# A change to a kernel

A Trainium2 kernel in Tile for eight cores. Each change is traced through the code before it is run; then its result is given, and at the end why.

## The inputs

From the reference program:

~~~python
kernel_name = 'mk_recurrent_d2_jaxref_r8_484435'
~~~

The reference program's inputs, by name, type and shape, before any split over the cores:

~~~text
L0_attn_x: bfloat16 [16, 256, 128]
L0_attn_W_qkv: bfloat16 [128, 384]
L0_attn_W_out: bfloat16 [128, 128]
L0_ffn_wg: bfloat16 [128, 8]
L0_ffn_W1: bfloat16 [8, 128, 512]
L0_ffn_b1: bfloat16 [8, 512]
L0_ffn_W2: bfloat16 [8, 512, 128]
L0_ffn_b2: bfloat16 [8, 128]
L1_attn_Wq: bfloat16 [128, 128]
L1_attn_Wk: bfloat16 [128, 128]
L1_attn_Wv: bfloat16 [128, 128]
L1_attn_Wo: bfloat16 [128, 128]
L1_attn_bo: bfloat16 [128]
L1_attn_denom_bias: bfloat16 [1, 16, 1, 1]
L1_ffn_cn_w1: bfloat16 [128, 128]
L1_ffn_cn_b1: bfloat16 [128]
L1_ffn_cn_w2: bfloat16 [128, 64]
L1_ffn_cn_b2: bfloat16 [64]
L1_ffn_cn_w3: bfloat16 [64, 32]
L1_ffn_cn_b3: bfloat16 [32]
L1_ffn_cn_w4: bfloat16 [32, 1]
L1_ffn_cn_b4: bfloat16 [1]
L1_ffn_gc_w1: bfloat16 [128, 64]
L1_ffn_gc_b1: bfloat16 [64]
L1_ffn_gc_w2: bfloat16 [64, 32]
L1_ffn_gc_b2: bfloat16 [32]
L1_ffn_gc_w3: bfloat16 [32, 1]
L1_ffn_gc_b3: bfloat16 [1]
L1_ffn_adaptive_range: bfloat16 [1]
~~~

## The kernel

This version passes the check below.

~~~python
import numpy as np
import ml_dtypes
from concourse import mybir
import concourse.bass as bass
BF = mybir.dt.bfloat16
F32 = mybir.dt.float32
FR = mybir.dt.float32r
A = mybir.AluOpType
ACT = mybir.ActivationFunctionType
X = mybir.AxisListType.X
NEG = -1e30
def input_shard_spec():
    return {"L0_attn_x": (("core_a", "core_b", "hbm"), None, None)}
def _tables():
    bf = ml_dtypes.bfloat16
    i = np.arange(128)
    m0 = np.where((i[None] <= i[:, None]) & (i[None] > i[:, None] - 32), 0.0, NEG)
    m1 = np.where(i[None] <= i[:, None], 0.0, NEG)
    def rows(m):
        return np.tile(m.reshape(4, 32, 128).transpose(1, 0, 2).reshape(32, 512), (4, 1))
    r = np.arange(32)
    atp = np.tile(np.where((i[None] >= 96) & (i[None] - 96 > r[:, None]), 0.0, NEG), (4, 1))
    i32 = np.tile(np.eye(32), (4, 1))
    rr, ch = i % 32, i // 32
    le, gt = r[:, None] <= rr[None], r[:, None] > rr[None]
    ma = np.where(ch % 2 == 0, le, gt)
    mb1 = np.where(ch % 2 == 1, le, gt)
    mb0 = mb1 & (ch != 0)
    ma, mb0, mb1 = [np.tile(np.where(m, 0.0, NEG), (4, 1)) for m in (ma, mb0, mb1)]
    eye = np.eye(128)
    ust = (i[:, None] < i[None]).astype(float)
    ones = np.ones((128, 128))
    lsel = np.zeros((128, 4, 128))
    for g in range(4):
        for j in range(4):
            lsel[32 * g + 8 * j, j] = 1
            lsel[32 * g + 8 * j + 1, j] = 1
    tm = np.zeros((128, 128))
    tm[:, 0:32] = eye[:, 64:96]
    tm[:, 32:64] = -eye[:, 96:128]
    tm[:, 64:96] = -eye[:, 0:32]
    tm[:, 96:128] = eye[:, 32:64]
    parts = dict(eye=eye, i32=i32, ma=ma, mb0=mb0, mb1=mb1, atp=atp, lsel=lsel.reshape(128, 512), at0=rows(m0),
                 ust=ust, ones=ones, tm=tm, as1=rows(m1.T), at1=rows(m1))
    off, o = {}, 0
    for k, v in parts.items():
        off[k] = (o, o + v.shape[1])
        o += v.shape[1]
    big = np.concatenate(list(parts.values()), 1).astype(bf)
    p = np.arange(128)
    jm = ((p[:, None] % 32) // 8 == np.arange(4)[None]).astype(np.float32)
    desc = np.tile((8.0 - np.arange(8))[None], (128, 1))
    small = np.concatenate([jm, jm * 8 ** -0.5, desc], 1).astype(np.float32)
    lt = (np.arange(8)[None] < np.arange(8)[:, None]).astype(np.float32)
    return big, off, small, lt
def kernel(tc, ins, outs):
    nc = tc.nc
    big, off, small, ltn = _tables()
    bigd = nc.inline_tensor(big)
    smalld = nc.inline_tensor(small)
    ltd = nc.inline_tensor(ltn)
    ET = mybir.EngineType
    pid = nc.sync.partition_id()
    with tc.tile_pool(name="c", bufs=1) as cp, tc.tile_pool(name="w", bufs=2) as wp, \
            tc.tile_pool(name="ps", bufs=1, space=bass.MemoryType.PSUM) as pp, \
            tc.manual_schedule(engines={ET.PE, ET.Activation, ET.DVE, ET.Pool, ET.SP}):
        nc.scalar.preload_act_table_set("natural_log_exp_and_others")
        x = cp.tile([128, 4, 128], BF, name="x")
        nc.sync.dma_start(x[:], ins["L0_attn_x"].rearrange("b t d -> (b t) d").rearrange("(n p) d -> p n d", p=128))
        wqkv = cp.tile([128, 384], BF, name="wqkv")
        nc.scalar.dma_start(wqkv[:], ins["L0_attn_W_qkv"][:, :])
        cb = cp.tile([128, big.shape[1]], BF, name="cb")
        NE = off["as1"][0]
        nc.sync.dma_start(cb[:, 0:NE], bigd[:, 0:NE])
        sm = cp.tile([128, 16], F32, name="sm")
        nc.scalar.dma_start(sm[:], smalld[:, :])
        wgb = cp.tile([128, 8], BF, name="wgb")
        nc.scalar.dma_start(wgb[:], ins["L0_ffn_wg"][:, :])
        C = {k: cb[:, a:b] for k, (a, b) in off.items()}
        jm = sm[:, 0:4]
        desc = sm[:, 8:16]
        wout = cp.tile([128, 128], BF, name="wout")
        nc.scalar.dma_start(wout[:], ins["L0_attn_W_out"][:, :])
        lt = cp.tile([128, 8], F32, name="lt")
        nc.sync.dma_start(lt[:], ltd[bass.ds(pid, 1), :].partition_broadcast(128))
        w1 = cp.tile([128, 8, 512], BF, name="w1")
        nc.sync.dma_start(w1[:], ins["L0_ffn_W1"].rearrange("e d f -> d e f"))
        b1r = cp.tile([8, 512], BF, name="b1r")
        nc.sync.dma_start(b1r[:], ins["L0_ffn_b1"][:, :])
        w2 = cp.tile([128, 8, 4, 128], BF, name="w2")
        nc.sync.dma_start(w2[:], ins["L0_ffn_W2"].rearrange("e (f c) d -> f e c d", c=4))
        b2r = cp.tile([1, 1024], BF, name="b2r")
        nc.sync.dma_start(b2r[:], ins["L0_ffn_b2"].rearrange("e d -> (e d)").unsqueeze(0))
        nc.sync.dma_start(cb[:, NE:], bigd[:, NE:])
        w4 = {}
        for n in ("Wk", "Wq", "Wv", "Wo"):
            w4[n] = cp.tile([128, 128], BF, name="l1" + n)
            nc.sync.dma_start(w4[n][:], ins["L1_attn_" + n][:, :])
        bo = cp.tile([1, 128], BF, name="bo")
        nc.sync.dma_start(bo[:], ins["L1_attn_bo"][:].unsqueeze(0))
        db = cp.tile([128, 16], BF, name="db")
        nc.sync.dma_start(db[:], ins["L1_attn_denom_bias"].rearrange("a h b c -> (a b c) h").partition_broadcast(128))
        cw = {}
        bcols = cp.tile([128, 16], BF, name="bcols")
        nc.gpsimd.memset(bcols[:], 0.0)
        bidx = {}
        for pre, dims in (("cn", [(128, 128), (128, 64), (64, 32), (32, 1)]), ("gc", [(128, 64), (64, 32), (32, 1)])):
            for li, (a, b) in enumerate(dims):
                nm = f"{pre}_w{li + 1}"
                t = cp.tile([a, b], BF, name=nm)
                nc.sync.dma_start(t[:], ins["L1_ffn_" + nm][:, :])
                cw[nm] = t
                bn = f"{pre}_b{li + 1}"
                ci = len(bidx)
                bidx[bn] = ci
                src = ins["L1_ffn_" + bn][:]
                if b == 1:
                    nc.sync.dma_start(bcols[:, ci:ci + 1], src.unsqueeze(0).partition_broadcast(128))
                else:
                    nc.sync.dma_start(bcols[0:b, ci:ci + 1], src.unsqueeze(1))
        nc.sync.dma_start(bcols[:, 7:8], ins["L1_ffn_adaptive_range"][:].unsqueeze(0).partition_broadcast(128))
        epsc = cp.tile([128, 1], F32, name="epsc")
        nc.gpsimd.memset(epsc[:], 1e-5)
        wqr = cp.tile([128, 256], FR, name="wqr")
        nc.gpsimd.tensor_copy(wqr[:], wqkv[:, 0:256])
        eyef = cp.tile([128, 128], F32, name="eyef")
        nc.gpsimd.tensor_copy(eyef[:], C["eye"])
        qE = cp.tile([128, 4, 192], FR, name="qE")
        qF = cp.tile([128, 2, 18, 32], FR, name="qF")
        nc.gpsimd.memset(qE[:, :, 64:128].bitcast(F32), 0.0)
        nc.gpsimd.memset(qF[:, :, 0:1, :].bitcast(F32), 0.0)
        for i in range(3):
            nc.gpsimd.memset(qF[:, :, 5 * i + 3:5 * i + 6, :].bitcast(F32), 0.0)
        nmz = []
        for i in range(4):
            z = cp.tile([128, 128], BF, name=f"nm_{i}")
            nc.gpsimd.memset(z[:], 0.0)
            nmz.append(z)
        va0 = cp.tile([128, 4, 16, 9], BF, name="va0")
        nc.gpsimd.memset(va0[:, :, :, 8:9], 1.0)
        va1 = cp.tile([128, 4, 16, 9], BF, name="va1")
        nc.gpsimd.memset(va1[:, :, :, 8:9], 1.0)
        wgf = cp.tile([128, 8], F32, name="wgf")
        nc.gpsimd.tensor_copy(wgf[:], wgb[:])
        ptp = []
        for i in range(2):
            z = cp.tile([128, 16, 128], BF, name=f"ptp{i}")
            nc.gpsimd.memset(z[:].rearrange("p a b -> p (a b)").bitcast(F32), 0.0)
            ptp.append(z)
        def PS(tag, dt=F32, shape=(128, 512), bufs=1):
            return pp.tile(list(shape), dt, name=tag, bufs=bufs)
        def MM():
            return PS("mm")
        def MMB():
            return pp.tile([128, 1024], BF, name="mm", bufs=1)
        mm = nc.tensor.matmul
        B32 = lambda ap: ap.unsqueeze(1).broadcast_to([32, 4, 32])
        i32 = C["i32"]
        def merge(*lanes):
            flat = []
            for lane in lanes:
                f = []
                for ops, fin in lane:
                    for i, o in enumerate(ops):
                        f.append((o, fin if i == len(ops) - 1 else None))
                flat.append(f)
            n = max(len(f) for f in flat)
            pos = [0] * len(flat)
            for i in range(n):
                for k, f in enumerate(flat):
                    while pos[k] < len(f) and pos[k] * n <= i * len(f):
                        o, fin = f[pos[k]]
                        pos[k] += 1
                        o()
                        if fin:
                            fin()
        def layernorm(src, dst, pfx, act):
            st = cp.tile([128, 4, 6], F32, name=pfx + "st")
            mv = cp.tile([128, 4, 2], F32, name=pfx + "mv")
            rs = cp.tile([128, 4], F32, name=pfx + "rs")
            for t in range(4):
                nc.vector.bn_stats(st[:, t, :], src[:, t, :])
            for t in range(4):
                nc.vector.bn_aggr(mv[:, t, :], st[:, t, :])
            nc.scalar.activation(rs[:], mv[:, :, 1], ACT.Ln, bias=epsc[:])
            nc.scalar.activation(rs[:], rs[:], ACT.Exp, scale=-0.5)
            for t in range(4):
                nc.vector.tensor_scalar(dst[:, t, :], src[:, t, :], mv[:, t, 0:1], rs[:, t:t + 1], A.subtract, A.mult)
        def st_task(L, t, kb, kind, g, km, q, nmT, pt, tag="ST", bufs=3):
            G = slice(32 * g, 32 * g + 32)
            tp = (32 * g, 0)
            nq = 32 if kind == "p" else 128
            h = {}
            def sv():
                if "s" not in h:
                    h["s"] = PS(tag, bufs=bufs)
                return h["s"][:, 0:4 * nq].rearrange("p (j k) -> p j k", j=4)
            def qj(j):
                mm(sv()[:, j, :], lhsT=km[G, j, kb * 128:kb * 128 + 128], rhs=q(G, t, nq), start=(j == 0), stop=False, tile_position=tp, skip_group_check=True)
            def mk(c):
                if kind == "p":
                    mm(sv(), lhsT=C["atp"][G, :], rhs=B32(i32[G, :]), start=False, stop=False, tile_position=tp, skip_group_check=True)
                else:
                    mm(sv()[:, :, 32 * c:32 * c + 32], lhsT=C[f"at{L}"][G, c * 128:(c + 1) * 128], rhs=B32(i32[G, :]), start=False, stop=False, tile_position=tp, skip_group_check=True)
            def nj(j):
                mm(sv()[:, j, :], lhsT=C["lsel"][G, j * 128:(j + 1) * 128], rhs=nmT[G, 0:nq], start=False, stop=(j == 3), tile_position=tp, skip_group_check=True)
            ops = [(lambda j=j: qj(j)) for j in range(4)]
            ops += [(lambda c=c: mk(c)) for c in range({"p": 1, "d": 4, "f": 0}[kind])]
            ops += [(lambda j=j: nj(j)) for j in range(4)]
            def fin():
                nc.scalar.activation(pt[:, 4 * g:4 * g + 4, 0:nq], sv(), ACT.Exp)
            return ops, fin
        def nm_T(nm):
            nt = MMB()
            nc.tensor.transpose(nt[:, 0:128], nm[:], C["eye"])
            nmT = wp.tile([128, 128], BF, name="nmT", bufs=4)
            nc.vector.tensor_copy(nmT[:], nt[:, 0:128])
            return nmT
        def pv_phase(t, pts, va, edb, oT):
            pv = PS("pv", shape=(128, 16, 9))
            for h in range(16):
                for bi, (pt, kb) in enumerate(pts):
                    mm(pv[:, h, :], lhsT=pt[:, h, :], rhs=va[:, kb, h, :], start=(bi == 0), stop=(bi == len(pts) - 1))
            rc = wp.tile([128, 16], F32, name="rc")
            if edb is not None:
                nc.vector.tensor_tensor(rc[:], pv[:, :, 8], edb[:], A.add)
                nc.vector.reciprocal(rc[:], rc[:])
            else:
                nc.vector.reciprocal(rc[:], pv[:, :, 8])
            o = wp.tile([128, 16, 8], BF, name="o")
            nc.vector.tensor_tensor(o[:], pv[:, :, 0:8], rc[:].unsqueeze(2).broadcast_to([128, 16, 8]), A.mult)
            def tail():
                ot = MMB()
                nc.tensor.transpose(ot[:, 0:128], o[:].rearrange("p h d -> p (h d)"), C["eye"])
                nc.scalar.activation(oT[:, t * 128:t * 128 + 128], ot[:, 0:128], ACT.Copy)
            return tail
        xn = cp.tile([128, 4, 128], F32, name="xn")
        layernorm(x, xn, "a", True)
        xf = cp.tile([128, 512], F32, name="xf")
        xr = cp.tile([128, 512], FR, name="xr")
        xb = cp.tile([128, 512], BF, name="xb")
        tps = PS("ST", bufs=3)
        for t in range(4):
            nc.tensor.transpose(tps[:, t * 128:(t + 1) * 128], xn[:, t, :], eyef[:])
        nc.vector.tensor_copy(xr[:], tps[:])
        nc.scalar.activation(xf[:], tps[:], ACT.Copy)
        nc.gpsimd.tensor_copy(xb[:], xf[:])
        km0 = cp.tile([128, 4, 512], FR, name="km0")
        kp = PS("ST", bufs=3)
        mm(kp[:], lhsT=wqr[:, 128:256], rhs=xr[:], start=True, stop=True)
        qp = PS("ST", bufs=3)
        mm(qp[:], lhsT=wqr[:, 0:128], rhs=xr[:], start=True, stop=True)
        SC = 8 ** -0.5
        for j in (0, 1):
            nc.vector.tensor_scalar(km0[:, j, :], kp[:], jm[:, j:j + 1], None, A.mult)
        for j in (2, 3):
            nc.scalar.activation(km0[:, j, :], kp[:], ACT.Copy, scale=jm[:, j:j + 1])
        nc.scalar.activation(qE[:].rearrange("p t (u k) -> p t u k", k=64)[:, :, 0:3:2, :], qp[:].rearrange("p (t u k) -> p t u k", u=2, k=64), ACT.Copy, scale=SC)
        qpb = qp[:].rearrange("p (b c k) -> p b c k", b=2, k=32)
        for i in range(3):
            nc.vector.tensor_scalar(qF[:, :, 5 * i + 1:5 * i + 3, :], qpb[:, :, 2 * i + 1:2 * i + 3, :], SC, None, A.mult)
        nc.vector.tensor_scalar(qF[:, :, 16:17, :], qpb[:, :, 7:8, :], SC, None, A.mult)
        mx0 = cp.tile([128, 4, 16], F32, name="mx0")
        def s0_task(b, g):
            G = slice(32 * g, 32 * g + 32)
            tp = (32 * g, 0)
            h = {}
            def out(tl, ab):
                if "s" not in h:
                    h["s"] = PS("S", bufs=3)
                return h["s"][:].rearrange("p (t j a k) -> p t j a k", t=2, j=4, a=2)[:, tl, :, ab, :]
            def op(tl, ab, lhsT, rhs, st, sp):
                mm(out(tl, ab), lhsT=lhsT, rhs=rhs, start=st, stop=sp, tile_position=tp, skip_group_check=True)
            ops = []
            for tl in range(2):
                t = 2 * b + tl
                K = lambda c: km0[G, :, b * 256 + c * 32:b * 256 + c * 32 + 32]
                F = lambda p0: qF[G, b, p0:p0 + 4, :]
                c0 = 4 * tl
                seq = [(0, qE[G, t, 0:128], K(c0)), (0, qE[G, t, 64:192], K(c0 + 2)), (0, C["ma"][G, :], B32(i32[G, :])),
                       (1, F(10 * tl), K(c0 + 1)), (1, F(10 * tl + 3), K(c0 + 3))]
                if tl:
                    seq.append((1, F(7), K(3)))
                seq.append((1, C[f"mb{tl}"][G, :], B32(i32[G, :])))
                for ab in range(2):
                    ss = [z for z in seq if z[0] == ab]
                    for i, z in enumerate(ss):
                        ops.append(lambda tl=tl, z=z, st=(i == 0), sp=(i == len(ss) - 1): op(tl, z[0], z[1], z[2], st, sp))
            def fin():
                nc.vector.tensor_reduce(mx0[:, 2 * b:2 * b + 2, 4 * g:4 * g + 4], h["s"][:].rearrange("p (t j k) -> p t j k", t=2, j=4), X, A.max)
            return ops, fin
        def nm0(t):
            nc.vector.tensor_scalar(nmz[t][:].rearrange("p (h e) -> p h e", e=8)[:, :, 0], mx0[:, t, :], -1.0, None, A.mult)
            return nm_T(nmz[t])
        q0 = lambda G, t, nq: qE[G, t, 0:32] if nq == 32 else qE[G, t, :].rearrange("p (u k) -> p u k", k=64)[:, 0:3:2, :]
        oT0 = cp.tile([128, 512], BF, name="oT0")
        merge([s0_task(0, 0), s0_task(0, 2)], [s0_task(0, 1), s0_task(0, 3)])
        vp = PS("ST", bufs=3)
        for t in range(4):
            mm(vp[:, t * 128:(t + 1) * 128], lhsT=xb[:, t * 128:(t + 1) * 128], rhs=wqkv[:, 256:384], start=True, stop=True)
        nc.scalar.activation(va0[:, :, :, 0:8], vp[:].rearrange("p (t h d) -> p t h d", t=4, h=16), ACT.Copy)
        lg = PS("pv", shape=(128, 4, 8))
        for t in range(4):
            mm(lg[:, t, :], lhsT=xf[:, t * 128:(t + 1) * 128], rhs=wgf[:], start=True, stop=True)
        nmT = {0: nm0(0), 1: nm0(1)}
        lgs = cp.tile([128, 4, 8], F32, name="lgs")
        nc.vector.tensor_copy(lgs[:], lg[:])
        pt = {t: wp.tile([128, 16, 128], BF, name="pt", bufs=4) for t in (0,)}
        ST = lambda t, g: st_task(0, t, t, "d", g, km0, q0, nmT[t], pt[t])
        STp = lambda t, g: st_task(0, t, t - 1, "p", g, km0, q0, nmT[t], ptp[t // 2])
        merge([s0_task(1, g) for g in range(4)], [ST(0, g) for g in (2, 3, 0, 1)])
        lmx = cp.tile([128, 4], F32, name="lmx")
        nc.vector.tensor_reduce(lmx[:], lgs[:], X, A.max)
        lb = lmx[:].unsqueeze(2).broadcast_to([128, 4, 8])
        nc.vector.tensor_tensor(lgs[:], lgs[:], lb, A.subtract)
        oh = cp.tile([128, 4, 8], F32, name="oh")
        db8 = desc.unsqueeze(1).broadcast_to([128, 4, 8])
        nc.vector.scalar_tensor_tensor(oh[:], lgs[:], 0.0, db8, A.is_ge, A.mult)
        nc.vector.tensor_reduce(lmx[:], oh[:], X, A.max)
        nc.vector.tensor_tensor(oh[:], lb, db8, A.is_equal)
        ohb = cp.tile([128, 4, 8], BF, name="ohb")
        nc.vector.tensor_copy(ohb[:], oh[:])
        pt[1] = wp.tile([128, 16, 128], BF, name="pt", bufs=4)
        merge([ST(1, 0), ST(1, 2)], [ST(1, 1), ST(1, 3)])
        le = cp.tile([128, 4, 8], F32, name="le")
        nc.scalar.activation(le[:], lgs[:], ACT.Exp)
        tail = pv_phase(0, [(pt[0], 0)], va0, None, oT0)
        merge([STp(1, 0), STp(1, 2)], [STp(1, 1), STp(1, 3)])
        rkp = MM()[:, 0:40].rearrange("p (t e) -> p t e", e=8)
        for t in range(5):
            for u in range(t):
                mm(rkp[:, t, :], lhsT=C["ones"], rhs=ohb[:, u, :], start=(u == 0), stop=(t == 4 and u == 3))
            if t < 4:
                mm(rkp[:, t, :], lhsT=C["ust"], rhs=ohb[:, t, :], start=(t == 0), stop=True)
        rk = cp.tile([128, 5, 8], F32, name="rk")
        nc.vector.tensor_copy(rk[:], rkp)
        every = cp.tile([128, 8, 8], F32, name="every")
        with tc.collective(replica_groups=[list(range(8))], shared_outs=[every[:]], sems=1) as cc:
            (recv,) = cc.sems
            cc.remote_dma_broadcast_einops(every[:], rk[:, 4, :], remote_sem=recv, repeat="R p f -> S p R f")
            cc.wait_inc(recv, 16, acquire=[every[:]])
        nmT[2] = nm0(2)
        nmT[3] = nm0(3)
        tail()
        pt[2] = wp.tile([128, 16, 128], BF, name="pt", bufs=4)
        merge([ST(2, 0), ST(2, 2)], [ST(2, 1), ST(2, 3)])
        tail = pv_phase(1, [(pt[1], 1), (ptp[0], 0)], va0, None, oT0)
        pt[3] = wp.tile([128, 16, 128], BF, name="pt", bufs=4)
        merge([ST(3, 0), ST(3, 2)], [ST(3, 1), ST(3, 3)])
        tail()
        tail = pv_phase(2, [(pt[2], 2)], va0, None, oT0)
        merge([STp(3, 0), STp(3, 2)], [STp(3, 1), STp(3, 3)])
        tail()
        tail = pv_phase(3, [(pt[3], 3), (ptp[1], 2)], va0, None, oT0)
        comb = cp.tile([128, 4], F32, name="comb")
        nc.vector.tensor_reduce(comb[:], le[:], X, A.add)
        nc.vector.reciprocal(comb[:], comb[:])
        base = cp.tile([128, 8], F32, name="base")
        ev2 = cp.tile([128, 8, 8], F32, name="ev2")
        nc.vector.tensor_tensor(ev2[:], every[:], lt[:].unsqueeze(2).broadcast_to([128, 8, 8]), A.mult)
        nc.vector.tensor_reduce(base[:], ev2[:].rearrange("p r e -> p e r"), X, A.add)
        vm = cp.tile([128, 4, 8], F32, name="vm")
        nc.vector.tensor_tensor(vm[:], rk[:, 0:4, :], base[:].unsqueeze(1).broadcast_to([128, 4, 8]), A.add)
        nc.vector.scalar_tensor_tensor(vm[:], vm[:], 640.5, oh[:], A.is_lt, A.mult)
        nc.vector.tensor_tensor(vm[:], vm[:], comb[:].unsqueeze(2).broadcast_to([128, 4, 8]), A.mult)
        b1p = MMB()
        for c in range(4):
            nc.tensor.transpose(b1p[:, 8 * c:8 * c + 8], b1r[:, c:512:4], C["eye"][0:8, 0:8])
        b1c = cp.tile([128, 4, 8], F32, name="b1c")
        nc.vector.tensor_copy(b1c[:], b1p[:, 0:32].rearrange("p (c e) -> p c e", e=8))
        acc = cp.tile([128, 4, 128], F32, name="acc")
        nc.gpsimd.memset(acc[:], 0.0)
        def moe_h(e):
            hts = []
            for c in range(4):
                hp = PS("ST", bufs=3)
                mm(hp[:], lhsT=w1[:, e, c:512:4], rhs=xb[:], start=True, stop=True)
                h = wp.tile([128, 512], BF, name=f"h{c}", bufs=2)
                nc.scalar.activation(h[:], hp[:], ACT.Gelu, bias=b1c[:, c, e:e + 1])
                hts.append(h)
            return hts
        def moe_y(e, hts):
            yp = PS("S", bufs=3)
            for t in range(4):
                ys = yp[:, t * 128:(t + 1) * 128]
                for c in range(4):
                    mm(ys, lhsT=hts[c][:, t * 128:(t + 1) * 128], rhs=w2[:, e, c, :], start=(c == 0), stop=False)
                mm(ys, lhsT=C["ones"][0:1, :], rhs=b2r[0:1, e * 128:(e + 1) * 128], start=False, stop=True)
                nc.vector.scalar_tensor_tensor(acc[:, t, :], ys, vm[:, t, e:e + 1], acc[:, t, :], A.mult, A.add)
        s0 = cp.tile([128, 4, 128], F32, name="s0")
        bc = cp.tile([128, 16], F32, name="bc")
        wT = {}
        prev = moe_h(0)
        tail()
        sp = MM()
        for t in range(4):
            mm(sp[:, t * 128:(t + 1) * 128], lhsT=oT0[:, t * 128:(t + 1) * 128], rhs=wout[:], start=True, stop=True)
        nc.vector.tensor_scalar(s0[:].rearrange("p a b -> p (a b)"), sp[:], 0.5, None, A.mult)
        for e in range(1, 9):
            nxt = moe_h(e) if e < 8 else None
            moe_y(e - 1, prev)
            prev = nxt
            if e == 3:
                for n in ("Wq", "Wk", "Wv", "Wo"):
                    wtp = MMB()
                    nc.tensor.transpose(wtp[:, 0:128], w4[n][:], C["eye"])
                    wT[n] = cp.tile([128, 128], FR if n in ("Wq", "Wk") else BF, name="T" + n)
                    nc.vector.tensor_copy(wT[n][:], wtp[:, 0:128])
            if e == 5:
                nc.vector.tensor_copy(bc[:], bcols[:])
                for dst, srcn, f in ((8, bidx["cn_b4"], .5), (9, bidx["gc_b3"], .5), (10, 7, .3), (11, 7, .7)):
                    nc.vector.tensor_scalar(bc[:, dst:dst + 1], bc[:, srcn:srcn + 1], f, None, A.mult)
        th = cp.tile([128, 4, 128], F32, name="th")
        nc.scalar.activation(th[:], acc[:], ACT.Tanh, scale=0.5)
        nc.vector.scalar_tensor_tensor(th[:], th[:], 1.0, acc[:], A.add, A.mult)
        nc.vector.tensor_tensor(th[:], th[:], s0[:], A.mult)
        x1 = cp.tile([128, 4, 128], F32, name="x1")
        nc.vector.tensor_tensor(x1[:], th[:], x[:], A.add)
        nc.scalar.preload_act_table_set("natural_log_exp_and_others")
        edb = cp.tile([128, 16], F32, name="edb")
        nc.scalar.activation(edb[:], db[:], ACT.Exp)
        xn1 = cp.tile([128, 4, 128], F32, name="xn1")
        layernorm(x1, xn1, "b", True)
        xr1 = cp.tile([128, 512], FR, name="xr1")
        xb1 = cp.tile([128, 512], BF, name="xb1")
        tps = PS("ST", bufs=3)
        for t in range(4):
            nc.tensor.transpose(tps[:, t * 128:(t + 1) * 128], xn1[:, t, :], eyef[:])
        nc.vector.tensor_copy(xr1[:], tps[:])
        nc.scalar.activation(xb1[:], tps[:], ACT.Copy)
        km1 = cp.tile([128, 4, 512], FR, name="km1")
        qT1 = cp.tile([128, 512], FR, name="qT1")
        kp = PS("ST", bufs=3)
        mm(kp[:], lhsT=wT["Wk"][:], rhs=xr1[:], start=True, stop=True)
        qp = PS("ST", bufs=3)
        mm(qp[:], lhsT=wT["Wq"][:], rhs=xr1[:], start=True, stop=True)
        for j in (0, 1):
            nc.vector.tensor_scalar(km1[:, j, :], kp[:], jm[:, j:j + 1], None, A.mult)
        for j in (2, 3):
            nc.scalar.activation(km1[:, j, :], kp[:], ACT.Copy, scale=jm[:, j:j + 1])
        nc.vector.tensor_scalar(qT1[:], qp[:], SC, None, A.mult)
        q1 = lambda G, t, nq: qT1[G, t * 128:t * 128 + nq]
        mx1 = cp.tile([128, 4, 2, 16], F32, name="mx1")
        oT1 = cp.tile([128, 512], BF, name="oT1")
        def s1_tasks(t):
            kbs = [(t, "d")] + ([(t - 1, "f")] if t % 2 else [])
            r = []
            for bi, (kb, kind) in enumerate(kbs):
                for g in range(4):
                    def mk(bi=bi, kb=kb, kind=kind, g=g):
                        G = slice(32 * g, 32 * g + 32)
                        tp = (32 * g, 0)
                        h = {}
                        def first():
                            h["s"] = PS("S", bufs=3)
                            mm(h["s"][:].rearrange("p (j k) -> p j k", j=4), lhsT=qT1[G, t * 128:(t + 1) * 128], rhs=km1[G, :, kb * 128:(kb + 1) * 128],
                               start=True, stop=(kind == "f"), tile_position=tp, skip_group_check=True)
                        def msk(c):
                            mm(h["s"][:].rearrange("p (j k) -> p j k", j=4)[:, :, 32 * c:32 * c + 32], lhsT=C["as1"][G, c * 128:(c + 1) * 128],
                               rhs=B32(i32[G, :]), start=False, stop=(c == 3), tile_position=tp, skip_group_check=True)
                        def fin():
                            nc.vector.tensor_reduce(mx1[:, t, bi, 4 * g:4 * g + 4], h["s"][:].rearrange("p (j k) -> p j k", j=4), X, A.max)
                        return [first] + ([(lambda c=c: msk(c)) for c in range(4)] if kind == "d" else []), fin
                    r.append(mk())
            return r
        def nm1(t):
            if t % 2:
                nc.vector.tensor_tensor(mx1[:, t, 0, :], mx1[:, t, 0, :], mx1[:, t, 1, :], A.max)
            hv = nmz[t][:].rearrange("p (h e) -> p h e", e=8)
            nc.vector.tensor_scalar(hv[:, :, 0], mx1[:, t, 0, :], -1.0, None, A.mult)
            nc.vector.scalar_tensor_tensor(hv[:, :, 1], mx1[:, t, 0, :], -1.0, hv[:, :, 0], A.mult, A.subtract)
            return nm_T(nmz[t])
        def st1_tasks(t, gs=(2, 3, 0, 1)):
            kbs = [(t, "d")] + ([(t - 1, "f")] if t % 2 else [])
            pts = [(wp.tile([128, 16, 128], BF, name="pt", bufs=4), kb) for kb, _ in kbs]
            return [st_task(1, t, kb, kind, g, km1, q1, nmT1[t], pts[bi][0]) for bi, (kb, kind) in enumerate(kbs) for g in gs], pts
        order = (0, 1, 3, 2)
        nmT1 = {}
        s = s1_tasks(0)
        merge(s[0::2], s[1::2])
        vp = PS("ST", bufs=3)
        for t in range(4):
            mm(vp[:, t * 128:(t + 1) * 128], lhsT=xb1[:, t * 128:(t + 1) * 128], rhs=wT["Wv"][:], start=True, stop=True)
        nc.scalar.activation(va1[:, :, :, 0:8], vp[:].rearrange("p (t h d) -> p t h d", t=4, h=16), ACT.Copy)
        tail = None
        pending = None
        for i, t in enumerate(order):
            nmT1[t] = nm1(t)
            sts, pts = st1_tasks(t)
            lanes = [sts]
            if i < 3:
                lanes.append(s1_tasks(order[i + 1]))
                merge(*lanes)
            else:
                merge(sts[0::2], sts[1::2])
            if pending:
                pending()
            tl = pv_phase(t, pts, va1, edb, oT1)
            pending = tl
        pending()
        s1 = cp.tile([128, 4, 128], F32, name="s1")
        sp = MM()
        for t in range(4):
            mm(sp[:, t * 128:(t + 1) * 128], lhsT=oT1[:, t * 128:(t + 1) * 128], rhs=wT["Wo"][:], start=True, stop=False)
            mm(sp[:, t * 128:(t + 1) * 128], lhsT=C["ones"][0:1, :], rhs=bo[:], start=False, stop=True)
        nc.scalar.activation(s1[:].rearrange("p a b -> p (a b)"), sp[:], ACT.Copy, scale=0.5)
        nc.scalar.preload_act_table_set("gelu_and_others")
        ctx = cp.tile([128, 2], F32, name="ctx")
        ctxb = cp.tile([128, 2], BF, name="ctxb")
        nc.vector.tensor_reduce(ctx[:], xr1[:].bitcast(F32).rearrange("p (b t) -> p b t", b=2), X, A.add)
        nc.vector.tensor_scalar(ctxb[:], ctx[:], 1.0 / 256, None, A.mult)
        g3b = cp.tile([32, 128], BF, name="g3b")
        nc.vector.tensor_copy(g3b[:], cw["gc_w3"][:].broadcast_to([32, 128]))
        c4b = cp.tile([32, 128], BF, name="c4b")
        nc.vector.tensor_copy(c4b[:], cw["cn_w4"][:].broadcast_to([32, 128]))
        cbb = cp.tile([128, 2], F32, name="cbb")
        def stage(w, cur, b, bias, width, func=ACT.Gelu, scale=1.0, dt=BF):
            p = PS("ST", bufs=3)
            mm(p[0:b, 0:width], lhsT=w, rhs=cur, start=True, stop=True)
            h = wp.tile([b, width], dt, name=f"fh{b}_{width}_{func == ACT.Tanh}", bufs=4)
            nc.scalar.activation(h[:], p[0:b, 0:width], func, bias=bc[0:b, bias:bias + 1], scale=scale)
            return h[:]
        h = stage(cw["gc_w1"][:], ctxb[:], 64, bidx["gc_b1"], 2)
        h = stage(cw["gc_w2"][:], h, 32, bidx["gc_b2"], 2)
        h = stage(g3b[:], h, 128, 9, 2, ACT.Tanh, 0.5, F32)
        nc.vector.tensor_scalar(cbb[:], h, bc[:, 11:12], 0.1, A.mult, A.add)
        tw = cp.tile([128, 512], BF, name="tw")
        tt0 = PS("S", bufs=3)
        mm(tt0[:], lhsT=C["tm"], rhs=xb1[:], start=True, stop=True)
        nc.vector.tensor_copy(tw[:], tt0[:])
        o = [xb1[:, 0:256], xb1[:, 256:512]]
        tv = [tw[:, 0:256], tw[:, 256:512]]
        W = 256
        for cyc in range(3):
            hh = list(o)
            for li, b in enumerate((128, 64, 32)):
                for k in range(2):
                    hh[k] = stage(cw[f"cn_w{li + 1}"][:], hh[k], b, bidx[f"cn_b{li + 1}"], W)
            for k in range(2):
                r = stage(c4b[:], hh[k], 128, 8, W, ACT.Tanh, 0.5)
                c = wp.tile([128, W], BF, name="cpl")
                nc.vector.tensor_scalar(c[:], r, bc[:, 10:11], cbb[:, k:k + 1], A.mult, A.add)
                ct = wp.tile([128, W], BF, name="ct")
                nc.vector.tensor_tensor(ct[:], c[:], tv[k], A.mult)
                on = wp.tile([128, W], BF, name="on", bufs=4)
                nc.vector.tensor_tensor(on[:], ct[:], o[k], A.add)
                if cyc < 2:
                    co = wp.tile([128, W], BF, name="co")
                    nc.vector.tensor_tensor(co[:], c[:], o[k], A.mult)
                    tn = wp.tile([128, W], BF, name="tn", bufs=4)
                    nc.vector.tensor_tensor(tn[:], tv[k], co[:], A.subtract)
                    tv[k] = tn[:]
                o[k] = on[:]
        mine = cp.tile([128, 4, 128], BF, name="mine")
        for k in range(2):
            sg = wp.tile([128, W], BF, name="sg")
            nc.scalar.activation(sg[:], o[k], ACT.Tanh, scale=0.5)
            gt = wp.tile([128, W], BF, name="gt")
            nc.vector.scalar_tensor_tensor(gt[:], sg[:], 1.0, o[k], A.add, A.mult)
            gp = pp.tile([128, 1024], BF, name="S", bufs=3)
            for t in range(2):
                nc.tensor.transpose(gp[:, t * 128:(t + 1) * 128], gt[:, t * 128:(t + 1) * 128], C["eye"])
            sg1 = wp.tile([128, 2, 128], F32, name="sg1")
            nc.vector.tensor_tensor(sg1[:], gp[:, 0:256].rearrange("p (a b) -> p a b", a=2), s1[:, 2 * k:2 * k + 2, :], A.mult)
            nc.vector.tensor_tensor(mine[:, 2 * k:2 * k + 2, :], sg1[:], x1[:, 2 * k:2 * k + 2, :], A.add)
        allo = cp.tile([128, 8, 512], BF, name="allo")
        with tc.collective(replica_groups=[list(range(8))], shared_outs=[allo[:]], sems=1) as cc:
            (recv,) = cc.sems
            cc.remote_dma_broadcast_einops(allo[:], mine[:].rearrange("p a b -> p (a b)"), remote_sem=recv, repeat="R p f -> S p R f")
            cc.wait_inc(recv, 16, acquire=[allo[:]])
        nc.sync.dma_start(outs[0].rearrange("b t d -> (b t) d").rearrange("(n p) d -> p n d", p=128),
                          allo[:].rearrange("p r (a b) -> p (r a) b", a=4))
~~~

## The check

Each version is built for the chip and then run in the instruction-level simulator with its race detector on. The run must end, and the outputs must be finite and agree with the reference within bounds. A version can fail by a data race, a semaphore race, a deadlock, NaN or inf, wrong values, a read of memory that it has not written, or a refusal by the build. The simulator fills memory that was never written with NaN and refuses most reads of bytes that still belong to an earlier tile. Tile gives a tile its slot at its first write; tiles of one tag take their slots in the order in which the code first writes them, while other ready work may be reordered; a deadlock over slots is found when the kernel is built.

## Change 1, to the kernel above

~~~diff
--- before.py
+++ after.py
@@ -147,6 +147,13 @@
             z = cp.tile([128, 16, 128], BF, name=f"ptp{i}")
             nc.gpsimd.memset(z[:].rearrange("p a b -> p (a b)").bitcast(F32), 0.0)
             ptp.append(z)
+        wz = cp.tile([128, 512], BF, name="wz")
+        nc.vector.memset(wz[:], 0.0)
+        pvb = pp.tile([128, 512], F32, name="pvb", bufs=1)
+        def fill(n):
+            for _ in range(n):
+                nc.tensor.matmul(pvb[:, 144:512], lhsT=wz[:, 0:128], rhs=wz[:, 128:496], start=True, stop=True, skip_group_check=True)
+        fill(14)
         def PS(tag, dt=F32, shape=(128, 512), bufs=1):
             return pp.tile(list(shape), dt, name=tag, bufs=bufs)
         def MM():
@@ -196,7 +203,7 @@
                     h["s"] = PS(tag, bufs=bufs)
                 return h["s"][:, 0:4 * nq].rearrange("p (j k) -> p j k", j=4)
             def qj(j):
-                mm(sv()[:, j, :], lhsT=km[G, j, kb * 128:kb * 128 + 128], rhs=q(G, t, nq), start=(j == 0), stop=False, tile_position=tp, skip_group_check=True)
+                mm(sv(), lhsT=km[G, kb * 128:kb * 128 + 128], rhs=q[t][G, :, 0:nq], start=True, stop=False, tile_position=tp, skip_group_check=True)
             def mk(c):
                 if kind == "p":
                     mm(sv(), lhsT=C["atp"][G, :], rhs=B32(i32[G, :]), start=False, stop=False, tile_position=tp, skip_group_check=True)
@@ -204,7 +211,7 @@
                     mm(sv()[:, :, 32 * c:32 * c + 32], lhsT=C[f"at{L}"][G, c * 128:(c + 1) * 128], rhs=B32(i32[G, :]), start=False, stop=False, tile_position=tp, skip_group_check=True)
             def nj(j):
                 mm(sv()[:, j, :], lhsT=C["lsel"][G, j * 128:(j + 1) * 128], rhs=nmT[G, 0:nq], start=False, stop=(j == 3), tile_position=tp, skip_group_check=True)
-            ops = [(lambda j=j: qj(j)) for j in range(4)]
+            ops = [lambda: qj(0)]
             ops += [(lambda c=c: mk(c)) for c in range({"p": 1, "d": 4, "f": 0}[kind])]
             ops += [(lambda j=j: nj(j)) for j in range(4)]
             def fin():
@@ -217,7 +224,7 @@
             nc.vector.tensor_copy(nmT[:], nt[:, 0:128])
             return nmT
         def pv_phase(t, pts, va, edb, oT):
-            pv = PS("pv", shape=(128, 16, 9))
+            pv = pvb[:, 0:144].rearrange("p (h d) -> p h d", d=9)
             for h in range(16):
                 for bi, (pt, kb) in enumerate(pts):
                     mm(pv[:, h, :], lhsT=pt[:, h, :], rhs=va[:, kb, h, :], start=(bi == 0), stop=(bi == len(pts) - 1))
@@ -246,6 +253,7 @@
         nc.scalar.activation(xf[:], tps[:], ACT.Copy)
         nc.gpsimd.tensor_copy(xb[:], xf[:])
         km0 = cp.tile([128, 4, 512], FR, name="km0")
+        fill(7)
         kp = PS("ST", bufs=3)
         mm(kp[:], lhsT=wqr[:, 128:256], rhs=xr[:], start=True, stop=True)
         qp = PS("ST", bufs=3)
@@ -257,9 +265,18 @@
             nc.scalar.activation(km0[:, j, :], kp[:], ACT.Copy, scale=jm[:, j:j + 1])
         nc.scalar.activation(qE[:].rearrange("p t (u k) -> p t u k", k=64)[:, :, 0:3:2, :], qp[:].rearrange("p (t u k) -> p t u k", u=2, k=64), ACT.Copy, scale=SC)
         qpb = qp[:].rearrange("p (b c k) -> p b c k", b=2, k=32)
+        kT0 = cp.tile([128, 512], FR, name="kT0")
+        nc.scalar.activation(kT0[:], kp[:], ACT.Copy)
+        q0 = []
+        for t in range(4):
+            qm = cp.tile([128, 4, 128], FR, name=f"qm0_{t}")
+            q0.append(qm)
+            qv = qE[:, t, :].rearrange("p (u k) -> p u k", k=64)[:, 0:3:2, :].unsqueeze(1).broadcast_to([128, 4, 2, 64])
+            nc.gpsimd.tensor_tensor(qm[:].rearrange("p j (u k) -> p j u k", k=64), qv, jm.unsqueeze(2).unsqueeze(3).broadcast_to([128, 4, 2, 64]), A.mult)
         for i in range(3):
             nc.vector.tensor_scalar(qF[:, :, 5 * i + 1:5 * i + 3, :], qpb[:, :, 2 * i + 1:2 * i + 3, :], SC, None, A.mult)
         nc.vector.tensor_scalar(qF[:, :, 16:17, :], qpb[:, :, 7:8, :], SC, None, A.mult)
+        fill(13)
         mx0 = cp.tile([128, 4, 16], F32, name="mx0")
         def s0_task(b, g):
             G = slice(32 * g, 32 * g + 32)
@@ -292,22 +309,22 @@
         def nm0(t):
             nc.vector.tensor_scalar(nmz[t][:].rearrange("p (h e) -> p h e", e=8)[:, :, 0], mx0[:, t, :], -1.0, None, A.mult)
             return nm_T(nmz[t])
-        q0 = lambda G, t, nq: qE[G, t, 0:32] if nq == 32 else qE[G, t, :].rearrange("p (u k) -> p u k", k=64)[:, 0:3:2, :]
         oT0 = cp.tile([128, 512], BF, name="oT0")
         merge([s0_task(0, 0), s0_task(0, 2)], [s0_task(0, 1), s0_task(0, 3)])
         vp = PS("ST", bufs=3)
         for t in range(4):
             mm(vp[:, t * 128:(t + 1) * 128], lhsT=xb[:, t * 128:(t + 1) * 128], rhs=wqkv[:, 256:384], start=True, stop=True)
         nc.scalar.activation(va0[:, :, :, 0:8], vp[:].rearrange("p (t h d) -> p t h d", t=4, h=16), ACT.Copy)
-        lg = PS("pv", shape=(128, 4, 8))
+        lg = MM()[:, 0:32].rearrange("p (t e) -> p t e", e=8)
         for t in range(4):
             mm(lg[:, t, :], lhsT=xf[:, t * 128:(t + 1) * 128], rhs=wgf[:], start=True, stop=True)
+        fill(8)
         nmT = {0: nm0(0), 1: nm0(1)}
         lgs = cp.tile([128, 4, 8], F32, name="lgs")
         nc.vector.tensor_copy(lgs[:], lg[:])
         pt = {t: wp.tile([128, 16, 128], BF, name="pt", bufs=4) for t in (0,)}
-        ST = lambda t, g: st_task(0, t, t, "d", g, km0, q0, nmT[t], pt[t])
-        STp = lambda t, g: st_task(0, t, t - 1, "p", g, km0, q0, nmT[t], ptp[t // 2])
+        ST = lambda t, g: st_task(0, t, t, "d", g, kT0, q0, nmT[t], pt[t])
+        STp = lambda t, g: st_task(0, t, t - 1, "p", g, kT0, q0, nmT[t], ptp[t // 2])
         merge([s0_task(1, g) for g in range(4)], [ST(0, g) for g in (2, 3, 0, 1)])
         lmx = cp.tile([128, 4], F32, name="lmx")
         nc.vector.tensor_reduce(lmx[:], lgs[:], X, A.max)
@@ -439,7 +456,14 @@
         for j in (2, 3):
             nc.scalar.activation(km1[:, j, :], kp[:], ACT.Copy, scale=jm[:, j:j + 1])
         nc.vector.tensor_scalar(qT1[:], qp[:], SC, None, A.mult)
-        q1 = lambda G, t, nq: qT1[G, t * 128:t * 128 + nq]
+        kT1 = cp.tile([128, 512], FR, name="kT1")
+        nc.scalar.activation(kT1[:], kp[:], ACT.Copy)
+        q1 = []
+        for t in range(4):
+            qm = cp.tile([128, 4, 128], FR, name=f"qm1_{t}")
+            q1.append(qm)
+        for t in (0, 1, 3, 2):
+            nc.gpsimd.tensor_tensor(q1[t][:], qT1[:, t * 128:(t + 1) * 128].unsqueeze(1).broadcast_to([128, 4, 128]), jm.unsqueeze(2).broadcast_to([128, 4, 128]), A.mult)
         mx1 = cp.tile([128, 4, 2, 16], F32, name="mx1")
         oT1 = cp.tile([128, 512], BF, name="oT1")
         def s1_tasks(t):
@@ -473,7 +497,7 @@
         def st1_tasks(t, gs=(2, 3, 0, 1)):
             kbs = [(t, "d")] + ([(t - 1, "f")] if t % 2 else [])
             pts = [(wp.tile([128, 16, 128], BF, name="pt", bufs=4), kb) for kb, _ in kbs]
-            return [st_task(1, t, kb, kind, g, km1, q1, nmT1[t], pts[bi][0]) for bi, (kb, kind) in enumerate(kbs) for g in gs], pts
+            return [st_task(1, t, kb, kind, g, kT1, q1, nmT1[t], pts[bi][0]) for bi, (kb, kind) in enumerate(kbs) for g in gs], pts
         order = (0, 1, 3, 2)
         nmT1 = {}
         s = s1_tasks(0)
~~~

### Trace

1. The hunks, in order.
- Hunk 1: SBUF tile `wz` (128x512 BF, zeroed by VectorE), PSUM tile `pvb` (128x512 F32, `bufs=1`), helper `fill(n)` writing `pvb[:, 144:512]`, and `fill(14)`.
- Hunk 2: `qj` becomes one matmul over all four j, from `km[G, kb*128:...]` and `q[t][G, :, 0:nq]`.
- Hunk 3: `ops` starts with that single call.
- Hunk 4: `pv` becomes a view of `pvb[:, 0:144]`; tag `pv` is gone there.
- Hunk 5: `fill(7)` before `kp`.
- Hunk 6: `kT0` (FR, 128x512), four `qm0_t` tiles (FR, 128x4x128) made on GpSimd from `qE` and `jm`, then `fill(13)`.
- Hunk 7: the `q0` lambda is removed; `lg` moves from tag `pv` to tag `mm`; `fill(8)` is added; `ST` and `STp` take `kT0`.
- Hunk 8: `kT1` and four `qm1_t` from `qT1` and `jm`.
- Hunk 9: `st1_tasks` takes `kT1`.

2. PSUM space. The tags after the change are `ST` 3, `S` 3, `mm` 1, `pvb` 1, which is 8 banks of 2 KiB. `pv` had two users, `pv_phase` and `lg`, and both moved away. `mm` is at most one bank (512 F32 or 1024 BF, 2048 bytes). The eight banks suffice exactly.

3. `fill` operands. `lhsT=wz[:, 0:128]` is 128x128 and `rhs=wz[:, 128:496]` is 128x368; the output 144:512 is 368 columns, in one bank. `wz` is fully written by `nc.vector.memset(wz[:], 0.0)` earlier in the code. Each fill has `start=True`, which clears the bits of the whole bank; could that spoil a pv accumulation? The fills are written at 14, 7, 13 and 8, all before `pv_phase(0, ...)`, and the Trainium skill's TensorE page says matmuls complete in program order. No pv group is open at a fill.

4. `pvb` reuse across phases. Phase t+1 writes `pv[:, 0, :]` in the bank that VectorE read for `rc` and `o` in phase t. These are accesses of one tile, so the write-after-read dependency is recorded and ordered. On PE the next phase comes after ST work, and the reads wait for nothing later on PE. No cycle arises there, and columns 144:512 are never read.

5. The new `qj`. For kind `d`, `sv()` is [128, 4, 128]; `lhsT` is 32x128 and `rhs` is `q[t][G, :, 0:128]`, 32x4x128, giving 512 output columns. For kind `p`, nq=32: rhs 32x4x32, 128 columns. Both operands are FR. `start=True` clears the bank once and covers every column that `mk` and `nj` later add to. The closing stop is `stop=(j == 3)` in `nj`. Mask arithmetic: before, k was multiplied by `jm[:, j]`; now q is. Since jm is 0 or 1, the products over the contracted rows are equal.

6. The q tiles. `qv` is `qE[:, t, :]` viewed as u=3, k=64, taking u=0 and 2, broadcast to [128, 4, 2, 64]; `jm` broadcasts to the same shape; the output view is `p j (u k)`. That is one partition dimension and three free ones. All operands are SBUF, so GpSimd may touch them. The `qE` parts read are written by the scalar activation just above. For `qm1_t`, `qT1` is written by `nc.vector.tensor_scalar(qT1[:], qp[:], ...)` before the loop, and all four t are produced. `kT0` and `kT1` are written from `kp` while that ST tile is live; the following `qp` is in another slot.

7. SBUF growth is 1 + 2 + 8 + 2 + 8 = 21 KiB per partition. The large existing tiles (`w1` 8, `w2` 8, `pt` 16, `ptp` 8, `km0` 8, `km1` 8, `allo` 8, `h` 8, `cb` about 6 KiB) and the small ones stay far below 208 KiB.

8. Tag `mm`, one slot, at hunk 7. The written sequence is:
- PE: four matmuls into `lg`, an `mm` tile; then eight fills.
- `nm0(0)`: VectorE writes `nmz[0]`; `nt = MMB()`, again tag `mm`; PE `nc.tensor.transpose(nt[:, 0:128], nm[:], C["eye"])`; VectorE `nc.vector.tensor_copy(nmT[:], nt[:, 0:128])`.
- `nm0(1)`: the same again.
- Only then VectorE `nc.vector.tensor_copy(lgs[:], lg[:])`.
Question: can `nt` get the slot? It receives it at its first write, the transpose, which needs `lg` released. `lg`'s only reader is the `lgs` copy, so the release comes after that copy.

9. Can the `lgs` copy run earlier? The whole body is under `tc.manual_schedule(engines={ET.PE, ET.Activation, ET.DVE, ET.Pool, ET.SP})`, which names VectorE, so VectorE's order is that of the code. ScalarE and VectorE queues are strict FIFO by the Trainium skill's PSUM page. The copy sits behind the `nmT` copy of `nm0(0)`, which waits for the transpose into `nt`. The circle is: transpose waits for the release of `lg`; release waits for the `lgs` copy; that waits behind the `nmT` copy; that waits for the transpose. Before the change, `lg` lived in tag `pv`, whose next user was `pv_phase(0)`, well after the copy, so the circle was absent.

10. Remaining `mm` users. `rkp` is copied by `nc.vector.tensor_copy(rk[:], rkp)` before the next `nm0(2)`; `sp`, `wtp`, `b1p` and `ot` each have their reader directly behind. Only `lg` holds the slot across another `mm` tile.

11. Weighing. The operands, banks and arithmetic of the new matmuls hold up, and no refusal at tracing shows in the printed lines. The slot circle on `mm` exists on the written order whatever the timing, and would be found while the kernel is built, ahead of any simulated value. The small doubt is whether the manual schedule lets the `lgs` copy move forward. The forecast is a deadlock over the `mm` slot.

Verdict before the run: it deadlocks (chance of passing: 6 in 100).

### Result

The version deadlocked.

~~~text
concourse.bass_interp.DeadlockException: Deadlock detected!
Tile mm_373 (needed by I-374, InstMatmult from kernel.py::222) is waiting for a slot of tag 'mm' (without tag= or offset=, a tile's tag is its name) of pool 'ps' (bufs=1); all of that tag's slots are held by mm_359.
If the tiles on a line above must be live at the same time, raise bufs= for their tag or give some of them another tag.
Core 0, ins I-376, InstTensorCopy from kernel.py::224 deadlocked waiting for instruction I-374, InstMatmult from kernel.py::222 to complete in instruction I-376
Core 0, ins I-377, InstTensorScalarPtr from kernel.py::310 deadlocked waiting for instruction I-376, InstTensorCopy from kernel.py::224 to start in instruction I-377
Core 0, ins I-379, InstMatmult from kernel.py::222 deadlocked waiting for instruction I-377, InstTensorScalarPtr from kernel.py::310 to complete in instruction I-379
Core 0, ins I-379, InstMatmult from kernel.py::222 deadlocked waiting for instruction I-374, InstMatmult from kernel.py::222 to start in instruction I-379
Core 0, ins I-381, InstTensorCopy from kernel.py::224 deadlocked waiting for instruction I-379, InstMatmult from kernel.py::222 to complete in instruction I-381
Core 0, ins I-381, InstTensorCopy from kernel.py::224 deadlocked waiting for instruction I-376, InstTensorCopy from kernel.py::224 to start in instruction I-381
Core 0, ins I-381, InstTensorCopy from kernel.py::224 deadlocked waiting for instruction I-377, InstTensorScalarPtr from kernel.py::310 to start in instruction I-381
Core 0, ins I-383, InstTensorCopy from kernel.py::324 deadlocked waiting for instruction I-381, InstTensorCopy from kernel.py::224 to start in instruction I-383
Core 0, ins I-386, InstMatmult from kernel.py::290 deadlocked waiting for instruction I-379, In
~~~

## Trying a fix

Steps 8 and 9 found it: `mm_359` is `lg`, `mm_373` is `nt` of `nm0(0)`, first written by I-374 (line 222). I-383 (line 324), the `lgs` copy, sits behind I-376 (line 224). The repair puts that copy before `nm0`. The message is cut.

~~~diff
--- before.py
+++ after.py
@@ -320,7 +320,7 @@
             mm(lg[:, t, :], lhsT=xf[:, t * 128:(t + 1) * 128], rhs=wgf[:], start=True, stop=True)
         fill(8)
-        nmT = {0: nm0(0), 1: nm0(1)}
         lgs = cp.tile([128, 4, 8], F32, name="lgs")
         nc.vector.tensor_copy(lgs[:], lg[:])
+        nmT = {0: nm0(0), 1: nm0(1)}
         pt = {t: wp.tile([128, 16, 128], BF, name="pt", bufs=4) for t in (0,)}
         ST = lambda t, g: st_task(0, t, t, "d", g, kT0, q0, nmT[t], pt[t])
~~~

The `lgs` copy then waits only for the four `lg` matmuls, whose inputs need nothing from `nm0`. It frees `mm` for both transposes in turn; later `mm` users already have their readers directly behind. Tile sizes and the 8 banks stay as they are. The remaining risk is a fault hidden by the deadlock, such as the mixed FR and F32 operands of the GpSimd products or the long-lived `pvb`; neither shows one on the printed lines. Chance of passing: 88 in 100.

The patched version passed the check.

The run confirms that the moved copy ends the slot deadlock; the patched version was not run on a chip. The patch cures the fault and keeps every part of the change. What it gives up is freedom on VectorE: `nm0(0)` now stands behind the `lgs` copy, hence behind the four `lg` matmuls. No other printed `mm` tile needs the same mend. The pass does not prove each hunk alone.

## Why change 1 failed

The deciding rule has two parts. A tag with `bufs=1` gives its slot to the next tile only after every use, read or write, of the tile that holds it; the message reports `mm_373` waiting for the slot that `mm_359` holds. Under `tc.manual_schedule`, which names `ET.DVE`, VectorE keeps the code's order, and the "to start" waits bear that out. Before the change `lg` had tag `pv`, not requested again until `pv_phase(0, ...)`, after the copy.

On a chip. The build stops while the instructions are being ordered, so no program exists and nothing reaches a chip.

The trace in hindsight. Steps 8 and 9 decided it, and they hold. The 21 KiB of growth, the 368 fill columns and the eight PSUM banks recount correctly. Step 10's "Only `lg` holds the slot across another `mm` tile" holds against `rkp`, `sp`, `wtp`, `b1p` and `ot`. The message settles step 11's doubt about the copy moving forward: VectorE's instructions wait for one another to start. The patched version keeps the fills in `pvb`, the merged `qj` matmul and the GpSimd products unchanged, so its pass shows that together they are accepted by the check.

To carry over. When a tile moves to a `bufs=1` tag under a manual schedule, list the next tile of that tag and check that every use of the first comes before anything on its engine that depends, directly or through other engines, on the second.
